# A change to a kernel

A Trainium2 kernel in raw Bass. Each change is traced through the code before it is run; then its result is given, and at the end why.

## The inputs

The reference program's inputs, by name, type and shape:

~~~text
x: float32 [8, 1024, 128]
adj: int32 [8, 1024, 1024]
L0_gnn_W: float32 [128, 128]
L0_gnn_a: float32 [256, 1]
L0_ffn_gamma: float32 [128]
L0_ffn_beta: float32 [128]
L0_ffn_Wr: float32 [128, 8]
L0_ffn_br: float32 [8]
L0_ffn_W1: float32 [8, 128, 256]
L0_ffn_b1: float32 [8, 256]
L0_ffn_W2: float32 [8, 256, 128]
L0_ffn_b2: float32 [8, 128]
L1_gnn_a0: float32 [128]
L1_gnn_a1: float32 [128]
L1_gnn_a2: float32 [128]
L1_gnn_a3: float32 [128]
L1_ffn_Wr: float32 [128, 8]
L1_ffn_br: float32 [8]
L1_ffn_W1: float32 [8, 128, 128]
L1_ffn_b1: float32 [8, 128]
L1_ffn_g1: float32 [8, 128]
L1_ffn_be1: float32 [8, 128]
L1_ffn_m1: float32 [8, 128]
L1_ffn_v1: float32 [8, 128]
L1_ffn_W2: float32 [8, 128, 128]
L1_ffn_b2: float32 [8, 128]
L1_ffn_g2: float32 [8, 128]
L1_ffn_be2: float32 [8, 128]
L1_ffn_m2: float32 [8, 128]
L1_ffn_v2: float32 [8, 128]
L1_ffn_Wo: float32 [8, 128, 128]
L1_ffn_bo: float32 [8, 128]
~~~

## The kernel

This version passes the check below. Parts that the changes do not touch are left out, as marked.

~~~python
from contextlib import ExitStack
import concourse.bass as bass
from concourse import mybir
F32 = mybir.dt.float32
BF16 = mybir.dt.bfloat16
I32 = mybir.dt.int32
ALU = mybir.AluOpType
ACT = mybir.ActivationFunctionType
AX_X = mybir.AxisListType.X
P = 128
HALF = 512
SLOPE = 0.2
# ... lines 13 to 24 left out
        self.start, self.per = self.base + self.n, per
# ... lines 26 to 34 left out
def program(nc, x, adj, p, out):
    B, N, D = x.shape
# ... lines 37 to 41 left out
    with ExitStack() as whole:
# ... lines 43 to 57 left out
        order = sb("order", [P, E])
# ... lines 59 to 75 left out
        at, R = {}, 0
# ... lines 77 to 153 left out
        def ln_stats(dve, b, ST, MV, stepsem, step, mv_ready):
            for t in range(NT):
                i = nc.vector.bn_stats(ST[:, t, :], X[:, bass.ds(b * N + t * P, P)])
# ... lines 157 to 166 left out
        def ln_apply(dve, b, MV, rs, XN, xn_at, rs_ready, xn_ready):
            dve.wait_ge(rs_ready, b + 1)
            for t in range(NT):
                i = nc.vector.tensor_scalar(XN[:, bass.ds(xn_at + t * P, P)], X[:, bass.ds(b * N + t * P, P)],
# ... lines 171 to 174 left out
        NB = 2 * B * N // HALF + E - 1
        FROM, TO, EXPERT = (sb(n, [1, NB], I32) for n in ("FROM", "TO", "EXPERT"))
        BLOCK = HALF
        SEATS = B * N + BLOCK
        SPARE = E * SEATS
        sorted_x = nc.dram_tensor("sorted_x", [E * SEATS + BLOCK, P], F32).ap()
        sorted_y = nc.dram_tensor("sorted_y", [NB * BLOCK, P], F32).ap()
        assert P % E == 0 and P // E * BLOCK >= B * N
        with ExitStack() as ctx:
# ... lines 184 to 209 left out
            before, ones = tile("before", [P, P], BF16), tile("ones", [P, P], BF16)
            zero = tile("zero", [P, BLOCK])
            mine, upto = tile("mine", [P, E]), tile("upto", [P, E])
            ip, ik = tile("ip", [P, 1], I32), tile("ik", [P, NB], I32)
            rowno, kth, hot = tile("rowno", [P, 1]), tile("kth", [P, NB]), tile("hot", [P, NB])
# ... lines 215 to 218 left out
            tail, koff, kspare = tile("tail", [1, E], I32), tile("koff", [1, NB]), tile("kspare", [1, NB])
# ... lines 220 to 251 left out
            def _(sp):
# ... lines 253 to 276 left out
                def clear(blocks):
                    for k in blocks:
                        sp.dma_start(sorted_y[k * BLOCK:(k + 1) * BLOCK, :].rearrange("(p t) d -> p t d", p=P), v
                                     ).then_inc(tails, 16)
                for b in range(2, B):
                    load(b)
                    keep(b - 1)
                    clear(range((b - 2) * NB // (B - 2), (b - 1) * NB // (B - 2)))
                keep(LAST)
                sp.wait_ge(kept, 16 * B)
                sp.dma_start(sorted_x[SPARE:SPARE + BLOCK, :].rearrange("(p t) d -> p t d", p=P), v).then_inc(tails, 16)
                sp.wait_ge(tail_ready, 1)
                for e in range(E):
                    row = sp.value_load(tail[0:1, e:e + 1], min_val=e * SEATS, max_val=e * SEATS + B * N)
                    sp.dma_start(sorted_x[bass.ds(row, BLOCK), :].rearrange("(p t) d -> p t d", p=P), v).then_inc(tails, 16)
                sp.wait_ge(tails, 16 * (E + 1 + NB))
            @block.gpsimd
            def _(pool):
# ... lines 295 to 320 left out
                def send(b, kts):
                    for kt in kts:
# ... lines 323 to 326 left out
                        g_.indirect_dma_start(sorted_x, bass.IndirectOffsetOnAxis(ap=AT_I[b % 2][:, kt:kt + 1], axis=0),
# ... lines 328 to 337 left out
                op(g_.iota, ik[:, :], [[1, NB]], base=0, channel_multiplier=0)
# ... lines 339 to 364 left out
            def _(pe):
# ... lines 366 to 503 left out
                pe.matmul(TC[0:1, 0:NB], rel[:, :], hot[:, :], start=True, stop=True)
                pe.matmul(TC[0:1, NB:2 * NB], ef[:, :], hot[:, :], start=True, stop=True)
                pe.matmul(TC[0:1, 2 * NB:3 * NB], dest[:, :], hot[:, :], start=True, stop=True)
                pe.matmul(TC[0:1, 3 * NB:4 * NB], minus1[:, :], hot[:, :], start=True, stop=True).then_inc(table_step, 1)
# ... lines 508 to 587 left out
            def _(dve):
# ... lines 589 to 720 left out
                def block_rows():
# ... lines 722 to 728 left out
                    op(v.tensor_scalar, jrow[:, :], jrow[:, :], float(BLOCK // E), None, ALU.mult)
# ... lines 730 to 732 left out
                    op(v.tensor_scalar, koff[:, :], kth[0:1, :], float(BLOCK), None, ALU.mult)
                def tables():
# ... lines 735 to 745 left out
                    v.scalar_tensor_tensor(out=dest[:, :], in0=dest[:, :], scalar=float(BLOCK), in1=jrow[:, :],
                                           op0=ALU.mult, op1=ALU.add)
                    v.tensor_scalar(hot[:, :], kth[:, :], got[:, :], used[:, :], ALU.is_equal, ALU.mult).then_inc(table_step, 1)
                    op(v.tensor_scalar, pick8[:, :], TB[:, 1:1 + E], float(BLOCK), -float(SPARE), ALU.mult, ALU.add)
# ... lines 750 to 752 left out
                    v.tensor_scalar(FROM[:, :], TC[0:1, 0:NB], float(SPARE), None, ALU.add)
                    v.tensor_copy(EXPERT[:, :], TC[0:1, NB:2 * NB])
                    op(v.scalar_tensor_tensor, out=kspare[:, :], in0=TC[0:1, 3 * NB:4 * NB], scalar=1.0, in1=koff[:, :],
                       op0=ALU.add, op1=ALU.mult)
                    v.tensor_tensor(TO[:, :], TC[0:1, 2 * NB:3 * NB], kspare[:, :], ALU.add)
# ... lines 758 to 801 left out
                    b, c = g // NT, g % NT
                    if c == 3 and b >= 1:
                        elu(b - 1)
                    shift(g)
                    if g >= 1:
                        share(g - 1)
                    if c == 0 and b >= 2:
                        seat(b - 2)
                    if c == 1 and b + 2 < B:
                        if b == 0:
                            dve.wait_ge(x_rest, 16 * (B - 2))
                        stats(b + 2)
                    if c == 3 and b == 0:
                        block_rows()
                    if c == 2 and b >= 2:
                        shares(b - 2)
                    if c == 4 and b >= 1:
                        add(b - 1)
                    if c == 4 and b < LAST:
                        parts(b + 1)
                    if c == 5 and b >= 1:
                        stats_r(b - 1)
                    if c == 6 and b < LAST:
                        copy_f1(b + 1)
                    if c == 6 and b >= 1:
                        choose_first(b - 1)
                    if b < LAST:
                        for t in ((0,), (), (1, 2, 3), (4, 5), (), (), (6,), (7,))[c]:
                            convert(b + 1, t)
                    if c == 7 and b >= 1:
                        choose_second(b - 1)
                    if c == 7 and b == 1:
                        variances()
                share(G - 1)
                seat(LAST - 1)
                elu(LAST)
                add(LAST)
                stats_r(LAST)
                shares(LAST - 1)
                op(v.tensor_reduce, lcol[:, :], excess[:, :], AX_X, ALU.max)
                dve.sem_inc(largest_step, 1)
                choose_first(LAST)
                choose_second(LAST)
                norm_r(LAST)
                seat(LAST)
                tables()
                shares(LAST)
                largest()
                batch_norms()
        XTN = sb("XTN", [P, B * N])
        FT = sb("FT", [P, N])
        early = sem("early")
        yb_stored = [sem(f"bb_yb_stored{q}") for q in range(2)]
        a0 = pcol[:, at["L1_gnn_a0"]:at["L1_gnn_a0"] + 1]
        mask0 = XTN[:, 0:2 * N].bitcast(BF16)
        x0t, x0ta = XTN[:, 2 * N:3 * N], XTN[:, 3 * N:4 * N]
        y0, y1 = (XTN[:, n * N:(n + 2) * N].rearrange("p (k d) -> p k d", d=P) for n in (6, 4))
        with ExitStack() as ctx:
            def tile(name, shape, dt=F32):
                return sb(name, shape, dt, ctx)
            XB, YB = tile("XB", [P, 3, 4, P]), tile("YB", [P, 2, 4, P])
            XT = tile("bbXT", [P, 2, BLOCK])
            G = tile("G", [P, 2, HC, BLOCK])
            W1E, W2E, B1E = tile("W1E", [P, 2, HID]), tile("W2E", [P, 2, HC * P]), tile("B1E", [P, 2, HC])
            ST, MV, RS = tile("bbST", [P, NT, 6]), tile("bbMV", [P, NT, 2]), tile("bbRS", [P, 2, NT])
            U, Y, M, XP = ([ctx.enter_context(nc.psum_tensor(f"b{n}{i}", [P, HALF], F32)) for i in range(2)]
                           for n in ("U", "Y", "N", "XP"))
            turned, xt_ready, w1_ready, w2_ready, u_ready, g_ready, y_ready, yb_ready = (sem("bb_" + n) for n in (
                "turned", "xt_ready", "w1_ready", "w2_ready", "u_ready", "g_ready", "y_ready", "yb_ready"))
            xb_loaded = [sem(f"bb_xb_loaded{q}") for q in range(3)]
            x0_step, x0_done = sem("bb_x0_step"), sem("bb_x0_done")
            X0_MEANS, X0_ROOT, X0_NORM, X0_TURNED, X0_READ = 1, 3, 5, 7, 9
            JOIN, NORM, TURN = 27, 33, 35
            assert HC == 2 and NB == 39 and NT == 8
            block = ctx.enter_context(nc.Block())
            @block.sync
            def _(sp):
                def load(k):
                    if k >= 3:
                        sp.wait_ge(turned, k - 2)
# ... lines 882 to 892 stand in the diff
                        dst, src = late_loads[w]
                        sp.dma_start(dst[:, e:e + 1, :], src[:, e:e + 1, :]).then_inc(late_loaded, 16)
                    elif w == 3:
                        sp.dma_start(mask0[:, e * HALF:(e + 1) * HALF], kept_masks[0, :, e * HALF:(e + 1) * HALF]
                                     ).then_inc(late_loaded, 16)
# ... lines 898 to 907 stand in the diff
                    for k in range(2):
                        col = b * 2 * NT + k * NT + t
                        nc.gpsimd.indirect_dma_start((y0, y1)[b][:, k * NT + t, :], None, sorted_y,
                                                     bass.IndirectOffsetOnAxis(ap=ROW_I[:, col:col + 1], axis=0)
                                                     ).then_inc(early, 16)
                for q in range(2):
                    pool.wait_ge(yb_stored[q], 16 * NT)
                for t in range(NT):
                    pool.wait_ge(turned, 18 + t)
                    gather(0, t)
                pool.wait_ge(x0_done, X0_MEANS)
                nc.gpsimd.tensor_tensor(RS[:, 0, :], MV[:, :, 1], eps8, ALU.add).then_inc(x0_done, 1)
                pool.wait_ge(x0_done, X0_MEANS + 1)
                nc.gpsimd.tensor_tensor(RS[:, 1, :], RS[:, 0, :], half8, ALU.pow).then_inc(x0_done, 1)
                for q in range(2):
                    pool.wait_ge(yb_stored[q], 16 * 2 * NT)
                pool.wait_ge(early, 16 * 2 * NT)
                for t in range(NT):
                    if 34 + t <= NB:
                        pool.wait_ge(turned, 34 + t)
                    gather(1, t)
            @block.tensor
            def _(pe):
                def turn(k):
                    pe.wait_ge(xb_loaded[k % 3], 16 * (k // 3 + 1))
                    for t in range(4):
                        j = pe.transpose(M[k % 2][:, t * P:(t + 1) * P], XB[:, k % 3, t, :], ident[:, :])
                    j.then_inc(turned, 1)
                def out(k):
                    q = k % 2
                    pe.wait_ge(g_ready, 2 * k + 2)
                    pe.wait_ge(w2_ready, k + 1)
                    if k >= 2:
                        pe.wait_ge(yb_ready, k - 1)
                    for c in range(HC):
                        for t in range(4):
                            j = pe.matmul(Y[q][:, t * P:(t + 1) * P], G[:, q, c, t * P:(t + 1) * P], W2E[:, q, c * P:(c + 1) * P],
                                          start=(c == 0 and t == 0), stop=(c == HC - 1 and t == 3))
                    j.then_inc(y_ready, 1)
                def work(k):
                    q = k % 2
                    pe.wait_ge(xt_ready, k + 1)
                    pe.wait_ge(w1_ready, k + 1)
                    for c in range(HC):
                        if k >= 1:
                            pe.wait_ge(g_ready, 2 * k - 1 + c)
                        pe.matmul(U[c][:, :], W1E[:, q, c * P:(c + 1) * P], XT[:, q, :], start=True, stop=True
                                  ).then_inc(u_ready, 1)
                def turn_x0(h):
                    pe.wait_ge(x0_done, X0_NORM)
                    for t in range(4 * h, 4 * h + 4):
                        j = pe.transpose(XP[h][:, t % 4 * P:(t % 4 + 1) * P], FT[:, t * P:(t + 1) * P], ident[:, :])
                    j.then_inc(x0_done, 1)
                turn(0)
                for k in range(NB):
                    work(k)
                    if k + 1 < NB:
                        turn(k + 1)
                    if k >= 1:
                        out(k - 1)
                    if k in (TURN, TURN + 1):
                        turn_x0(k - TURN)
                out(NB - 1)
            @block.scalar
            def _(act):
                def copy_xt(k):
                    act.wait_ge(turned, k + 1)
                    nc.scalar.activation(XT[:, k % 2, :], M[k % 2][:, :], ACT.Identity,
                                         bias=pcol[:, at["L0_ffn_beta"]:at["L0_ffn_beta"] + 1],
                                         scale=pcol[:, at["L0_ffn_gamma"]:at["L0_ffn_gamma"] + 1]).then_inc(xt_ready, 1)
                def gelu(k, c):
                    act.wait_ge(u_ready, 2 * k + c + 1)
                    if c == 0 and k >= 2:
                        act.wait_ge(y_ready, k - 1)
                    nc.scalar.activation(G[:, k % 2, c, :], U[c][:, :], ACT.Gelu, bias=B1E[:, k % 2, c:c + 1]).then_inc(g_ready, 1)
# ... lines 983 to 997 stand in the diff
                step = Count()
                joined_at, stats_at = {}, {}
                def expert(k):
                    return dve.value_load(EXPERT[0:1, k:k + 1], min_val=0, max_val=E - 1)
                def first_weights(k, e):
                    if k >= 2:
                        dve.wait_ge(g_ready, 2 * k - 2)
                    v.tensor_copy(B1E[:, k % 2, :], pcol[:, bass.ds(e * HC + at["L0_ffn_b1"], HC)])
                    v.tensor_copy(W1E[:, k % 2, :], W1[:, bass.ds(e * HID, HID)]).then_inc(w1_ready, 1)
                def second_weights(k, e):
                    v.tensor_copy(W2E[:, k % 2, :], W2[:, bass.ds(e * HC * P, HC * P)]).then_inc(w2_ready, 1)
                def finish(k, e):
                    dve.wait_ge(y_ready, k + 1)
                    if k >= 2:
                        dve.wait_ge(yb_stored[k % 2], 16 * (k // 2))
                    v.tensor_tensor(YB[:, k % 2, :, :], Y[k % 2][:, :].rearrange("p (t d) -> p t d", d=P),
                                    b20[:, bass.ds(e * P, P)].unsqueeze(1).to_broadcast([P, 4, P]), ALU.add
                                    ).then_inc(yb_ready, 1)
                def rows(t):
                    return X[:, t * P:(t + 1) * P]
                def join(t):
                    for k in range(2):
                        if k == 1:
                            dve.wait_ge(x0_step, joined_at[t])
                        v.scalar_tensor_tensor(out=rows(t), in0=y0[:, k * NT + t, :], scalar=SHARE[:, k * NT + t:k * NT + t + 1],
                                               in1=rows(t), op0=ALU.mult, op1=ALU.add).then_inc(x0_step, 1)
                        joined_at[t] = step.next()
                def stats(t):
                    dve.wait_ge(x0_step, joined_at[t])
                    v.bn_stats(ST[:, t, :], rows(t)).then_inc(x0_step, 1)
                    stats_at[t] = step.next()
                def mean(t):
                    dve.wait_ge(x0_step, stats_at[t])
                    i = v.bn_aggr(MV[:, t, :], ST[:, t, :])
                    if t == NT - 1:
                        i.then_inc(x0_done, 1)
                def norm(h):
                    dve.wait_ge(x0_done, X0_ROOT)
                    for t in range(4 * h, 4 * h + 4):
                        i = v.tensor_scalar(FT[:, t * P:(t + 1) * P], rows(t), MV[:, t, 0:1], RS[:, 1, t:t + 1],
                                            ALU.subtract, ALU.mult)
                    i.then_inc(x0_done, 1)
                def weigh(h):
                    dve.wait_ge(x0_done, X0_READ)
                    v.tensor_scalar(x0ta[:, h * HALF:(h + 1) * HALF], x0t[:, h * HALF:(h + 1) * HALF], a0, None, ALU.mult)
                e = expert(0)
                first_weights(0, e)
                second_weights(0, e)
                for k in range(NB):
                    done, e = e, expert(k + 1) if k + 1 < NB else None
                    if k + 1 < NB:
                        first_weights(k + 1, e)
                    if k >= 1:
                        finish(k - 1, last)
                    if k + 1 < NB:
                        second_weights(k + 1, e)
                    last = done
                    if JOIN <= k < JOIN + 4:
                        if k == JOIN:
                            dve.wait_ge(early, 16 * 2 * NT)
                        for t in (2 * (k - JOIN), 2 * (k - JOIN) + 1):
                            join(t)
                    if JOIN + 1 <= k < JOIN + 5:
                        for t in (2 * (k - JOIN) - 2, 2 * (k - JOIN) - 1):
                            stats(t)
                            mean(t)
                    if k in (NORM, NORM + 1):
                        norm(k - NORM)
                    if k == TURN + 3:
                        for h in range(2):
                            weigh(h)
                finish(NB - 1, last)
        shared_sems = {}
        def either(name):
            if name not in shared_sems:
                shared_sems[name] = sem("c_" + name)
            return shared_sems[name]
        def edge_attention(kinds, ctx, pre):
            def tile(name, shape, dt=F32):
                return sb(pre + name, shape, dt, ctx)
            ADJ = tile("ADJ", [P, 4, N], I32)
            NK = tile("NK", [P, 2, kinds, N], BF16)
            AK = tile("AK", [P, 2, kinds, P])
            ST, MV, RS = tile("ST", [P, NT, 6]), tile("MV", [P, NT, 2]), tile("RS", [P, 2, NT])
            MVN, RSN = tile("MVN", [P, NT, 2]), tile("RSN", [P, 2, NT])
            YG = W1[:, :].rearrange("p (k d) -> p k d", d=P)
            ROW_B = tile("ROW_B", [P, 2 * NT], I32)
            XN = tile("XN", [P, N])
            XNN = b20
            XB, XT = W2, tile("XT", [P, 2 * N])
            ACC = tile("ACC", [P, 2, N]) if kinds > 1 else None
            R4, Y, PR, PT = (tile(n, [P, 2, N]) for n in ("R4", "Y", "PR", "PT"))
            MX, NMX, Z, RZ = (tile(n, [P, 2]) for n in ("MX", "NMX", "Z", "RZ"))
            T = [ctx.enter_context(nc.psum_tensor(f"{pre}T{i}", [P, N], F32)) for i in range(2)]
            TP = [ctx.enter_context(nc.psum_tensor(f"{pre}TP{i}", [P, HALF], F32)) for i in range(2)]
            O = ctx.enter_context(nc.psum_tensor(pre + "O", [P, HALF], F32))
            M = ctx.enter_context(nc.psum_tensor(pre + "M", [P, HALF], F32))
            (mv_ready, rs_ready, xn_ready, dstep, pstep, xt_ps, xt_ready, made, t_ready, t_read, acc_ready, r4_ready, y_ready,
             shift_ready, pr_ready, pv_done, x_added, xb_ready, next_mv_ready, next_rs_ready, next_xn_ready, nt_ps, nt_ready,
             ft_ready, row_ready, joined) = (either(n) for n in (
                 "mv_ready", "rs_ready", "xn_ready", "dve_step", "pool_step", "xt_ps", "xt_ready", "made", "t_ready",
                 "t_read", "acc_ready", "r4_ready", "y_ready", "shift_ready", "pr_ready", "pv_done", "x_added", "xb_ready",
                 "next_mv_ready", "next_rs_ready", "next_xn_ready", "nt_ps", "nt_ready", "ft_ready", "row_ready",
                 "joined"))
            tp_ps, tp_read = ([either(f"{n}{h}") for h in range(2)] for n in ("tp_ps", "tp_read"))
            gathered = [either(f"gathered{k}") for k in range(2)]
            loaded = [either(f"adj_loaded{i}") for i in range(4)]
            K = kinds
            LAST = B - 1
            block = ctx.enter_context(nc.Block())
            @block.sync
            def _(sp):
                def load(b):
                    for t in range(NT):
                        wait(sp, made, b * NT + t - 3)
                        sp.dma_start(ADJ[:, t % 4, :], adj[bass.ds(b, 1), t * P:(t + 1) * P, :].rearrange("o p i -> (o p) i")
                                     ).then_inc(loaded[t % 4], 16)
                load(0)
                with sp.Fori(1, B) as b:
                    load(b)
            @block.gpsimd
            def _(pool):
                step = Count()
                def batch(b):
                    ln_root(pool, b, MV, RS, pstep, step, mv_ready, rs_ready)
                    pool.wait_ge(xn_ready, b + 1)
                    nc.gpsimd.tensor_copy(XB[:, bass.ds((b % 2) * N, N)], XN[:, :]).then_inc(xb_ready, 1)
                def root_next(b):
                    ln_root(pool, b, MVN, RSN, pstep, step, next_mv_ready, next_rs_ready)
                def feature(b):
                    pool.wait_ge(nt_ready, 2 * b + 2)
                    hold(pool, ft_ready, b + 1)
                    nc.gpsimd.tensor_tensor(FT[:, :], FT[:, :], XTN[:, bass.ds(b * N, N)], ALU.add).then_inc(ft_ready, 1)
                def gather(b):
                    if reached(b, 2):
                        hold(pool, joined, 2 * b - 2)
                    nc.gpsimd.tensor_copy(ROW_B[:, :], ROW_I[:, bass.ds(b * 2 * NT, 2 * NT)]).then_inc(row_ready, 1)
                    hold(pool, row_ready, b)
                    for t in range(2 * NT):
                        nc.gpsimd.indirect_dma_start(YG[:, t, :], None, sorted_y,
                                                     bass.IndirectOffsetOnAxis(ap=ROW_B[:, t:t + 1], axis=0)
                                                     ).then_inc(gathered[t // NT], 16)
                pool.wait_ge(early, 32 * 2 * NT)
                for q in range(2):
                    pool.wait_ge(yb_stored[q], 16 * ((NB + 1 - q) // 2))
                gather(1)
                nc.gpsimd.memset(FT[:, :], 0.0).then_inc(ft_ready, 1)
                batch(0)
                batch(1)
                gather(2)
                with pool.Fori(2, B - 1) as b:
                    step.loop(b - 2, 2)
                    root_next(b - 2)
                    batch(b)
                    gather(b + 1)
                    feature(b - 2)
                step.end(B - 3)
                root_next(B - 3)
                batch(B - 1)
                feature(B - 3)
                root_next(B - 2)
                feature(B - 2)
                pool.wait_ge(ft_ready, B)
            @block.tensor
            def _(pe):
                def turn_x(b, h, second=False):
                    pe.wait_ge(xn_ready, b + 1)
                    if h == 1 or second:
                        hold(pe, xt_ready, 2 * b + h)
                    elif reached(b, 2):
                        hold(pe, nt_ready, 2 * b - 2)
                    for t in range(4):
                        i = pe.transpose(M[:, t * P:(t + 1) * P], XN[:, bass.ts(4 * h + t, P)], ident[:, :])
                    i.then_inc(xt_ps, 1)
                def turn_next(b, h, turned):
                    pe.wait_ge(next_xn_ready, b + 1)
                    if h == 0:
                        hold(pe, xt_ready, turned)
                    else:
                        hold(pe, nt_ready, 2 * b + 1)
                    for t in range(4):
                        i = pe.transpose(M[:, t * P:(t + 1) * P], XNN[:, bass.ts(4 * h + t, P)], ident[:, :])
                    i.then_inc(nt_ps, 1)
                def scores(b, r):
                    g = b * NT + r
                    hold(pe, made, g + 1)
                    for k in range(K):
                        t = T[k % 2] if K > 1 else T[r % 2]
                        if reached(g * K + k, 2):
                            hold(pe, t_read, g * K + k - 1)
                        for h in range(2):
                            pe.matmul(t[:, h * HALF:(h + 1) * HALF], AK[:, r % 2, k, :],
                                      XT[:, bass.ds((b % 2) * N + h * HALF, HALF)], start=True, stop=False)
                            i = pe.matmul(t[:, h * HALF:(h + 1) * HALF], blockI[:, :], NK[:, r % 2, k, h * HALF:(h + 1) * HALF],
                                          start=False, stop=True)
                        i.then_inc(t_ready, 1)
                def turn_p(b, r):
                    pe.wait_ge(pr_ready, b * NT + r + 1)
                    for h in range(2):
                        wait(pe, tp_read[h], b * NT + r)
# ... lines 1198 to 1201 left out
                def attend(b, r):
# ... lines 1203 to 1205 left out
                    for h in range(2):
                        hold(pe, tp_read[h], b * NT + r + 1)
                        for c in range(4 * h, 4 * h + 4):
                            i = pe.matmul(O[:, 0:P], PT[:, r % 2, c * P:(c + 1) * P], XB[:, bass.ds((b % 2) * N + c * P, P)],
# ... lines 1210 to 1238 left out
            def _(act):
                def copy_xt(b, h):
# ... lines 1241 to 1243 left out
                    nc.scalar.copy(XT[:, bass.ds((b % 2) * N + h * HALF, HALF)], M[:, :]).then_inc(xt_ready, 1)
                def copy_next(b, h):
                    act.wait_ge(nt_ps, 2 * b + h + 1)
                    nc.scalar.copy(XTN[:, bass.ds(b * N + h * HALF, HALF)], M[:, :]).then_inc(nt_ready, 1)
# ... lines 1248 to 1292 left out
            def _(dve):
                step = Count()
                def make(b, r):
# ... lines 1296 to 1299 left out
                    for k in range(K):
                        nc.vector.tensor_scalar(AK[:, r % 2, k, :], XT[:, bass.ds((b % 2) * N + r * P, P)],
# ... lines 1302 to 1330 left out
                def add(b, r):
# ... lines 1332 to 1335 left out
                    xb = X[:, bass.ds(b * N + r * P, P)]
# ... lines 1337 to 1343 left out
                def join(b, k):
                    hold(dve, gathered[k], 16 * NT * b)
                    for t in range(NT):
                        xb = X[:, bass.ds((b * NT + t) * P, P)]
                        i = nc.vector.scalar_tensor_tensor(out=xb, in0=YG[:, k * NT + t, :],
                                                           scalar=SHARE[:, bass.ds((b * 2 + k) * NT + t, 1)], in1=xb,
# ... lines 1350 to 1369 left out
                            add(b - 1, NT - 2 + r)
                        if not first:
                            if r == 1:
                                stats_next(b - 1)
                            if r == 3:
                                norm_next(b - 1)
                        if not last:
                            for k in range(2):
                                if r == ((2, 3) if first else (0, 2))[k]:
                                    join(b + 1, k)
                            if r == 4:
                                ln_stats(dve, b + 1, ST, MV, dstep, step, mv_ready)
                            if r == 5:
                                norm(b + 1)
                ln_stats(dve, 0, ST, MV, dstep, step, mv_ready)
                norm(0)
                make(0, 0)
                batch(0, True, False)
                with dve.Fori(1, LAST) as b:
                    step.loop(b - 1, 10)
                    batch(b, False, False)
                step.end(LAST - 1)
                batch(LAST, False, True)
                copy_p(LAST, NT - 1)
                add(LAST, NT - 2)
                add(LAST, NT - 1)
        def one_kind(ctx):
            def tile(name, shape, dt=F32):
                return sb("f_" + name, shape, dt, ctx)
            RING = 4
            MK = tile("MK", [P, RING, N], BF16)
            XN, XT, XTA = tile("XN", [P, 2, N]), tile("XT", [P, 2, N]), tile("XTA", [P, 2, N])
            R4, Y, PT = tile("R4", [P, 2, N]), tile("Y", [P, 3, N]), tile("PT", [P, 2, N])
            LOW, Z, RZ = tile("LOW", [P, RING]), tile("Z", [P, RING]), tile("RZ", [P, RING])
            ST, MV, RS = tile("ST", [P, NT, 6]), tile("MV", [P, NT, 2]), tile("RS", [P, 2, NT])
            STN, MVN, RSN = tile("STN", [P, NT, 6]), tile("MVN", [P, 2, NT, 2]), tile("RSN", [P, 2, NT])
            YG = [w[:, :].rearrange("p (k d) -> p k d", d=P) for w in (W1, W2)]
            XNN = b20
            T = [ctx.enter_context(nc.psum_tensor(f"f_T{i}", [P, N], F32)) for i in range(2)]
            TP = [ctx.enter_context(nc.psum_tensor(f"f_TP{i}", [P, HALF], F32)) for i in range(2)]
            O = ctx.enter_context(nc.psum_tensor("f_O", [P, HALF], F32))
            M = ctx.enter_context(nc.psum_tensor("f_M", [P, HALF], F32))
            def xn(b):
                return FT[:, :] if b == 0 else XN[:, b % 2, :]
            def xt(b):
                return x0t if b == 0 else XT[:, b % 2, :]
            def xta(b):
                return x0ta if b == 0 else XTA[:, b % 2, :]
            def mask(g):
                return mask0[:, g * N:(g + 1) * N] if g < RING else MK[:, g % RING, :]
            (mv_ready, rs_ready, xn_ready, dstep, pstep, m_ps, m_read, xta_ready, t_ready, r4_ready, y_ready, pr_ready,
             pv_done, x_added, next_mv_ready, next_rs_ready, next_xn_ready, ft_ready, joined) = (either(n) for n in (
                 "mv_ready", "rs_ready", "xn_ready", "dve_step", "pool_step", "xt_ps", "xt_ready", "made", "t_ready",
                 "r4_ready", "y_ready", "pr_ready", "pv_done", "x_added", "next_mv_ready", "next_rs_ready", "next_xn_ready",
                 "ft_ready", "joined"))
            tp_ps, pt_ready = ([either(f"{n}{h}") for h in range(2)] for n in ("tp_ps", "tp_read"))
            gathered = [either(n) for n in ("gathered0", "gathered1", "acc_ready", "xb_ready")]
            loaded = [either(f"adj_loaded{i}") for i in range(RING)]
            LAST, G = B - 1, B * NT
            turned = {}
            def turn_at(b, r):
                own, after = None, None
                if b < LAST:
                    if r == (6 if b == 0 else 5):
                        after = ("x", b + 1, 0)
                    if r == (7 if b == 0 else 6):
                        own = ("x", b + 1, 1)
                    if b > 0 and r == 7:
                        after = ("n", b - 1, 0)
                    if b > 1 and r == 0:
                        after = ("n", b - 2, 1)
                elif r in (0, 6, 7):
                    after = ("n", b - 2 + (r > 0), (1, 0, 1)[(0, 6, 7).index(r)])
                return own, after
            uses = []
            for b_ in range(B):
                for r_ in range(NT):
                    uses += [u for u in turn_at(b_, r_) if u]
            nth = {u: i for i, u in enumerate(uses)}
            assert len(nth) == len(uses) == 4 * B - 4
            block = ctx.enter_context(nc.Block())
            @block.sync
            def _(sp):
                for g in range(RING, G):
                    if g >= 2 * RING:
                        sp.wait_ge(t_ready, g - RING + 1)
                    sp.dma_start(MK[:, g % RING, :], kept_masks[g // NT, :, g % NT * N:(g % NT + 1) * N]
                                 ).then_inc(loaded[g % RING], 16)
            @block.gpsimd
            def _(pool):
                step = Count()
                def gather(b, tiles):
                    for t in tiles:
                        if t == 0 and b >= 4:
                            pool.wait_ge(joined, 2 * NT * (b - 2))
                        if t % 2 == 0 and b > 2:
                            pool.wait_ge(gathered[t // 2], 64 * (b - 2))
                        for k in range(2):
                            at_ = b * 2 * NT + k * NT + t
                            nc.gpsimd.indirect_dma_start(YG[b % 2][:, k * NT + t, :], None, sorted_y,
                                                         bass.IndirectOffsetOnAxis(ap=ROW_I[:, at_:at_ + 1], axis=0)
                                                         ).then_inc(gathered[t // 2], 16)
                def root(b):
                    ln_root(pool, b - 1, MV, RS, pstep, step, mv_ready, rs_ready)
                def root_next(b):
                    ln_root(pool, b, MVN[:, b % 2, :, :], RSN, pstep, step, next_mv_ready, next_rs_ready)
                def feature(b):
                    pool.wait_ge(m_read, nth["n", b, 1] + 1)
                    if b == 0:
                        pool.wait_ge(pv_done, NT)
                        nc.gpsimd.tensor_copy(FT[:, :], XTN[:, 0:N]).then_inc(ft_ready, 1)
                        return
                    pool.wait_ge(ft_ready, b)
                    nc.gpsimd.tensor_tensor(FT[:, :], FT[:, :], XTN[:, b * N:(b + 1) * N], ALU.add).then_inc(ft_ready, 1)
                for b in range(B):
                    for r in range(NT):
                        if b + 2 < B:
                            if b == 0 and r == 0:
                                for q in range(2):
                                    pool.wait_ge(yb_stored[q], 16 * ((NB + 1 - q) // 2))
                            pool.wait_ge(t_ready, b * NT + r + 1)
                            gather(b + 2, (r,))
                        if r == 1 and b > 1:
                            feature(b - 2)
                        if r == 3 and b < LAST:
                            root(b + 1)
                        if r == 3 and b > 0:
                            root_next(b - 1)
                feature(LAST - 1)
                pool.wait_ge(ft_ready, B - 1)
            @block.tensor
            def _(pe):
                def turn(use):
                    kind, b, h = use
                    pe.wait_ge(next_xn_ready if kind == "n" else xn_ready, b + (kind == "n"))
                    if nth[use] > 0:
                        pe.wait_ge(m_read, nth[use])
                    for t in range(4 * h, 4 * h + 4):
                        src = XNN[:, t * P:(t + 1) * P] if kind == "n" else xn(b)[:, t * P:(t + 1) * P]
                        i = pe.transpose(M[:, t % 4 * P:(t % 4 + 1) * P], src, ident[:, :])
                    i.then_inc(m_ps, 1)
                def scores(g):
                    b, r = g // NT, g % NT
                    if r == 0 and b >= 1:
                        pe.wait_ge(xta_ready, 2 * b)
                    if g >= 2:
                        pe.wait_ge(y_ready, g - 1)
                    for h in range(2):
                        pe.matmul(T[g % 2][:, h * HALF:(h + 1) * HALF], xta(b)[:, r * P:(r + 1) * P],
                                  xt(b)[:, h * HALF:(h + 1) * HALF], start=True, stop=False)
                        if h == 0 and g == 0:
                            pe.wait_ge(late_loaded, 16 * E * (len(late_loads) + 1))
                        if h == 0 and g >= RING:
                            pe.wait_ge(loaded[g % RING], 16 * (g // RING))
                        i = pe.matmul(T[g % 2][:, h * HALF:(h + 1) * HALF], identb[:, :], mask(g)[:, h * HALF:(h + 1) * HALF],
                                      start=False, stop=True)
                    i.then_inc(t_ready, 1)
                def turn_p(g):
                    pe.wait_ge(pr_ready, g + 1)
                    for h in range(2):
                        if g >= 1:
                            pe.wait_ge(pt_ready[h], g)
                        for c in range(4 * h, 4 * h + 4):
                            i = pe.transpose(TP[h][:, c % 4 * P:(c % 4 + 1) * P], Y[:, g % 3, c * P:(c + 1) * P], ident[:, :])
                        i.then_inc(tp_ps[h], 1)
                def attend(g):
# ... lines 1536 to 1707 left out
        several = nc.values_load(flag[:, :], min_val=0, max_val=1)
# ... lines 1709 to 1992 left out
~~~

## The check

Each version is built for the chip and then run in the instruction-level simulator with its race detector on. The run must end, and the outputs must be finite and agree with the reference within bounds. A version can fail by a data race, a semaphore race, a deadlock, NaN or inf, wrong values, a read of memory that it has not written, or a refusal by the build. The simulator fills memory that was never written with NaN and refuses most reads of bytes that still belong to an earlier tile.

## Change 1, to the kernel above

~~~diff
--- before.py
+++ after.py
@@ -882,11 +882,6 @@
                     row = sp.value_load(FROM[0:1, k:k + 1], min_val=0, max_val=SPARE)
                     sp.dma_start(XB[:, k % 3, :, :], sorted_x[bass.ds(row, BLOCK), :].rearrange("(t p) d -> p t d", p=P)
                                  ).then_inc(xb_loaded[k % 3], 16)
-                def store(k):
-                    sp.wait_ge(yb_ready, k + 1)
-                    row = sp.value_load(TO[0:1, k:k + 1], min_val=0, max_val=(NB - 1) * BLOCK)
-                    sp.dma_start(sorted_y[bass.ds(row, BLOCK), :].rearrange("(t p) d -> p t d", p=P), YB[:, k % 2, :, :]
-                                 ).then_inc(yb_stored[k % 2], 16)
                 def late(k):
                     w, e = k // E, k % E
                     if w < 3:
@@ -898,10 +893,7 @@
                 for k in range(NB):
                     load(k)
                     if k >= 3:
-                        store(k - 3)
                         late(k - 3)
-                for k in range(NB - 3, NB):
-                    store(k)
             @block.gpsimd
             def _(pool):
                 def gather(b, t):
@@ -983,15 +975,24 @@
                 def copy_x0(h):
                     act.wait_ge(x0_done, X0_TURNED)
                     nc.scalar.copy(x0t[:, h * HALF:(h + 1) * HALF], XP[h][:, :]).then_inc(x0_done, 1)
+                def store(k):
+                    act.wait_ge(yb_ready, k + 1)
+                    row = act.value_load(TO[0:1, k:k + 1], min_val=0, max_val=(NB - 1) * BLOCK)
+                    nc.scalar.dma_start(sorted_y[bass.ds(row, BLOCK), :].rearrange("(t p) d -> p t d", p=P), YB[:, k % 2, :, :]
+                                        ).then_inc(yb_stored[k % 2], 16)
                 copy_xt(0)
                 for k in range(NB):
                     for c in range(HC):
                         gelu(k, c)
                     if k + 1 < NB:
                         copy_xt(k + 1)
+                    if k >= 2:
+                        store(k - 2)
                     if k == TURN + 2:
                         for h in range(2):
                             copy_x0(h)
+                for k in range(NB - 2, NB):
+                    store(k)
             @block.vector
             def _(dve):
                 v = nc.vector
~~~

### Trace

1. The hunks in order.
 - Hunk 1 deletes `store(k)` from the sync block: wait on `yb_ready`, load of `TO`, DMA `YB[:, k % 2]` to `sorted_y`, +16 on `yb_stored[k % 2]`.
 - Hunk 2 deletes the calls `store(k - 3)` and the tail loop for NB-3 to NB-1. `load(k)` and `late(k - 3)` stay.
 - Hunk 3 defines the same `store` on the scalar queue. It is called as `store(k - 2)` after `copy_xt(k + 1)`, with a tail for k = 37, 38. Shapes, rows and semaphores are unchanged.

2. Legality. A DMA issued from ACT is HWDGE by the Trainium skill's DMA page. This one is a plain fp32 copy from SBUF to DRAM, with no cast, accumulate or PSUM operand. `YB[:, k % 2, :, :]` is [128, 4, 128] and the destination is rearranged to the same shape. `TO` is written by `v.tensor_tensor(TO[:, :], ...)` in an earlier block, so `act.value_load(TO...)` reads written bytes. This closes.

3. Does the scalar queue now block itself? NB = 39.
 - At ACT k = 2: `gelu(2, 0)`, `gelu(2, 1)`, `copy_xt(3)`, then `store(0)` waiting `yb_ready` >= 1. That is `finish(0)` in DVE trip 1, which needs `y_ready` >= 1. `out(0)` in PE trip 1 needs `g_ready` >= 2, already given.
 - Middle trip k = 20: `store(18)` needs `yb_ready` >= 19, from `finish(18)` in DVE trip 19. It waits `yb_stored[0]` >= 144, the nine stores 0 to 16; `store(16)` was issued in ACT trip 18. `out(18)` needs `g_ready` >= 38 from `gelu(18, 1)`. All are behind ACT's position.
 - Last trips: `finish(37)` needs `yb_stored[1]` >= 288, stores 1 to 35, and `store(35)` is in ACT trip 37. `finish(38)` needs `yb_stored[0]` >= 304, stores 0 to 36, with `store(36)` in ACT trip 38. No cycle.

4. Could `store(35)`, now before `copy_x0` at k = 37, close a loop with X0? It needs `finish(35)` in DVE trip 36. `weigh` waits `X0_READ` = 9 only in DVE trip 38, after `finish(37)`. `turn_x0` waits `X0_NORM` = 5 in PE trips 35 and 36, supplied by `norm` in DVE trips 33 and 34. `finish(33)` needs `out(33)`, which PE issues in trip 34. Nothing waits on `copy_x0` earlier, so this closes.

5. The early gathers. Pool waits `yb_stored[q]` >= 128, meaning stores 0 to 15, issued by ACT trip 17. `gather(0, 7)` needs `turned` >= 25, and DVE asks for `early` >= 256 only at k = 27. The second wait is 256 per q, stores 0 to 31, issued by ACT trip 33. `gather(1, 5)` needs `turned` >= 39, from `turn(38)`. These close.

6. Could two stores feed one `yb_stored` semaphore at once? `store(k)` waits `yb_ready` >= k+1. The DVE's `finish(k)` had already waited `yb_stored[k % 2]` >= 16*(k//2), which counts every earlier store of that parity. One DMA is in flight per semaphore. The same two waits order the write of `YB` before its store, and its overwrite after the store two blocks back.

7. Sync without stores. `load(k)` still waits `turned` >= k-2 for slot k % 3. `late(k - 3)` loses the pacing of `yb_ready` >= k-2. Its mask pieces go to `mask0` = XTN[:, 0:2N], apart from y1 (4N to 6N), y0 (6N to 8N) and `x0t`/`x0ta` (2N to 4N). The three `late_loads` destinations are left out, so nothing is concluded about them.

8. The end of the block. Stores 37 and 38 are issued last, and no line in this block waits for their completion. DVE's last wait covers only store 36 on slot 0. The next phase's pool waits `yb_stored[q]` >= 16*((NB+1-q)//2), 320 and 304, so completion is awaited only there, and by pool alone. Who may overwrite `YB` before that?

9. `YB` is a tile of a context that has closed, so its bytes can be given to the next phase.
 - Sizes per partition in allocation order: `XB` is 3*4*128*4 = 6144 B, at offsets 0 to 6144 of that context. `YB` is 4096 B: slot 0 at 6144 to 8192, slot 1 at 8192 to 10240.
 - In `one_kind` the first tile is `MK`: RING 4 * 1024 * 2 B = 8192 B at 0 to 8192. If the context starts at the same base, `MK[:, 3]` is exactly 6144 to 8192, the bytes of `YB[:, 0]`, read by store 38.
 - In `edge_attention` the first tile is `ADJ`, 16384 B. Its slots 1 and 2 (4096 to 12288) cover both `YB` slots.

10. Are those writes held back? In `one_kind`, sync runs `for g in range(RING, G)`. For g = 7, `if g >= 2 * RING` is false, so the DMA into `MK[:, 3]` goes without any wait. In `edge_attention`, `load(0)` passes negative or zero thresholds for t = 0 to 3. Neither waits on `yb_stored`.

11. What ordered them before? Store 38 and the `MK`/`ADJ` loads were all on the sync queue. The skill's DMA page says that in one queue of one SDMA engine, when a later descriptor completes, an earlier one has finished reading. The pair is read first, write second, which is the case that order covers when both spread alike over 128 partitions. Now store 38 is on ACT's row and the load on SP's. Engines round-robin between rows and no read-before-write order holds across them. A barrier at the block's end orders engines, not store 38 still in flight on ACT's queue; the surviving waits on `yb_stored` in the next phase point the same way.

12. Other users of those bytes in `one_kind`: `XN[:, 0]` starts at 8192, over `YB` slot 1. It is first used for b = 2, since xn(0) is `FT`. The b = 2 root comes from pool after its `yb_stored` waits, so that use closes. The open one is the sync DMA of g = 7.

13. Weighing. Waits, counts and legality inside the block close, so a deadlock or semaphore race is not indicated. The fault met first is the unordered pair: store 38, from ACT's queue, reads `YB[:, 0]`, while sync's ring load in the next phase writes the same bytes. It rests on the next context reusing the base address and on the block's end not awaiting store 38; lines between the phases are left out. The forecast is a data race reported at the phase change.

Verdict before the run: it fails with a data race (chance of passing: 27 in 100).

### Result

The version failed with a data race.

~~~text
RaceCondition: Single-core race (core 0)
WRITE(f_MK) without proper synchronization with prior op READ(YB) that updates bb_yb_stored0 to 320, but this WRITE only waited on bb_yb_stored0 >= 304. Both are SDMA packets (numbered per (queue, engine) ring, over the whole run, in the order their producers registered them): prior is packets on HWDGE queue of Activation (qActDynamicHW) engines 0,1,2,3,4,5,6,7,8,9,10,11,12,13,14,15 (#38 on engine 0); current is packets on HWDGE queue of SP (qSPDynamicHW) engines 0,1,2,3,4,5,6,7,8,9,10,11,12,13,14,15 (#231 on engine 0): different DMA queues, and nothing but a waited semaphore orders packets ac [cut]
Prior Instruction I-7634 : ACT DMACopy out=[dt.float32@sorted_y_set:R[Activation_tmp_7632][[128, 128], [16384, 4], [1, 128]], R64[Activation_bcreg1_lo:Activation_bcreg1_hi]] in=[dt.float32@YB_set:[[1024, 128], [128, 4], [1, 128]], R64[Activation_bcreg1_lo:Activation_bcreg1_hi]] queue=qActDynamicHW mode=Copy oob_is_err=True cce_op=AluOpType.bypass single_packet=False ant_dge_precooked=True  update:S[bb_yb_stored0]+=16
Current Instruction I-13427 :  SP DMACopy out=[dt.bfloat16@f_MK_set+3072:[[4096, 128], [1, 1024]]] in=[dt.bfloat16@masks_set+7168:[[8192, 128], [1, 1024]]] queue=qSPDynamicHW mode=Copy oob_is_err=True cce_op=AluOpType.bypass single_packet=False ant_dge_precooked=True  update:S[c_adj_loaded3]+=16
~~~

## Trying a fix

Steps 9 to 11 found it: `I-7634` is store 38 on ACT's queue, `I-13427` sync's `f_MK` load for g = 7, holding only 304 of 320. Sync must await both `yb_stored` totals before its block ends, covering `ADJ` too. The message is cut.

~~~diff
--- before.py
+++ after.py
@@ -895,4 +895,6 @@
                     if k >= 3:
                         late(k - 3)
+                for q in range(2):
+                    sp.wait_ge(yb_stored[q], 16 * ((NB + 1 - q) // 2))
             @block.gpsimd
             def _(pool):
~~~

Slot 0 receives 20 stores and slot 1 receives 19, so the waits ask for 320 and 304, both reachable. ACT and DVE need nothing from sync after its last load, so no cycle appears. Sync then holds both reads of `YB` finished before any later load. The remaining risk is a second race hidden behind this one, perhaps from the changed order of stores and other DMAs in left-out lines; passing is likely. Chance of passing: 88 in 100.

The patched version passed the check.

The pass confirms that the unfinished read of `YB` was the fault met, and that no second fault hid behind it in this check. Cover for `ADJ` follows from the code, but no message tested it; the patched version was not run on a chip. The patch cures the fault and keeps the move to ACT. It holds sync until the last stores are complete, so sync's next loads cannot overlap them. By the printed lines the waits could also stand before `load(0)` and the `g` loop; the lines between the phases are left out.

## Why change 1 failed

The deciding rule is in the Trainium skill's DMA page: within one queue of one SDMA engine, a completed later descriptor means that the earlier one has finished reading. Different queue rows are served in turn with no such order. Before the change the last store and the ring load shared SP's queue, and both are spread alike by partition over the 16 engines, so the read and the write of a byte fell in one ring; that protected these bytes. A chip could overwrite `YB` before the store reads it, corrupting the `sorted_y` rows that `store(38)` writes, whose start comes from `TO`; not run.

The trace in hindsight. The forecast was right, and steps 9 to 11 decided it. The recount gives 6144 B for `XB`, 2048 B per `YB` slot, and final counts of 320 and 304. Two things were assumed: the reused base address, and that the block's end does not await store 38; the message bears out both for this pair. Step 7 left open the `late_loads` destinations, whose pacing was loosened; the patched version keeps that change and passes, which settles it for the check only. The second exposure, `ADJ` in `edge_attention`, is covered by the waits at the end of the earlier sync block; no message names it.

To carry over. When a DMA moves to another issuing queue, look inside and past its block for later DMAs that overwrite its source bytes, and for earlier DMAs whose source bytes it overwrites, where only sharing a ring of the old queue ordered the pair. The later DMA of each such pair now needs another order: one cure is to order it after the full completion count of the earlier one, by a wait on its own issuing engine or through another engine that has waited.
